# A change to a kernel

A Trainium2 kernel in raw Bass. Each change is traced through the code before it is run; then its result is given, and at the end why.

## The inputs

From the reference program:

~~~python
kernel_name = 'mk_flamingo_gated_d1_seqx_r4_f5d297'
~~~

The reference program's inputs, by name, type and shape:

~~~text
x: float32 [4, 512, 512]
ctx_512: float32 [4, 512, 128]
g_xattn: float32 [1]
g_ffn: float32 [1]
L0_xattn_W: float32 [1, 256]
L0_xattn_b: float32 [1]
L0_ffn_w1: float32 [1408, 512]
L0_ffn_w2: float32 [1408, 512]
L0_ffn_w3: float32 [512, 1408]
~~~

## The kernel

This version passes the check below. Lines that stand in the diff are not repeated here, as marked.

~~~python
from contextlib import ExitStack
import concourse.bass as bass
from concourse import mybir
ALU = mybir.AluOpType
ACT = mybir.ActivationFunctionType
F32 = mybir.dt.float32
F16 = mybir.dt.float16
AX_X = mybir.AxisListType.X
P = 128
BANK = 512
LN_EPS = 1e-5
RMS_EPS = 1e-6
QUANT_EPS = 1e-5
# ... lines 14 to 19 stand in the diff
    DC = ctx_in.shape[2]
    H = w1.shape[0]
    T = B * N // P
    TB = N // P
    KD = D // P
    KH = H // P
    CHUNKS = [(c, min(c + BANK, H)) for c in range(0, H, BANK)]
    NC = len(CHUNKS)
    WCOUNT = float(H * D)
    x_t = x.rearrange("b (t p) d -> (b t) p d", p=P)
    out_t = out.rearrange("b (t p) d -> (b t) p d", p=P)
    ctx_t = ctx_in.rearrange("b (t p) d -> b p t d", p=P)
    w_t = [w1.rearrange("(t p) d -> p t d", p=P), w2.rearrange("(t p) d -> p t d", p=P),
           w3.rearrange("(t p) h -> p t h", p=P)]
    W_ROWS = [KH, KH, KD]
    PIECES = [[(0, 3), (3, 6), (6, 9), (9, 11)], [(0, 3), (3, 6), (6, 9), (9, 11)],
              [(0, 1), (1, 2), (2, 3), (3, 4)]]
    NP = 4
    GROUPS = [(j, min(j + 2, KH)) for j in range(0, KH, 2)]
    NG = len(GROUPS)
    HALVES = [(0, 8), (8, KH)]
    es = ExitStack()
    with es:
        def sb(name, shape, dt=F32):
            return es.enter_context(nc.sbuf_tensor(name, shape, dt))
        def sem(name):
            return es.enter_context(nc.semaphore(name))
# ... lines 47 to 61 stand in the diff
        th_ring = sb("th_ring", [P, 2, D])
        x1_all = sb("x1_all", [P, T, D])
        xn_ring = sb("xn_ring", [P, 4, D])
        xqT = sb("xqT", [P, 4, KD, P], F16)
        raw_room = sb("raw_room", [P, KH * D])
        raw2 = sb("raw2", [P, KH * D])
        raw3 = sb("raw3", [P, KH * D])
        h_ring = raw_room[:, 0:3 * H].rearrange("p (s h) -> p s h", s=3)
        hqT = raw_room[:, 3 * H:4 * H].bitcast(F16).rearrange("p (s k t) -> p s k t", s=2, k=KH)
        raw = [raw_room[:, :].rearrange("p (t d) -> p t d", d=D), raw2[:, :].rearrange("p (t d) -> p t d", d=D),
               raw3[:, :].rearrange("p (t h) -> p t h", h=H)]
        raw_low = [raw_room[:, :].bitcast(F16).rearrange("p (t d u) -> p t d u", d=D, u=2)[:, :, :, 0],
                   raw2[:, :].bitcast(F16).rearrange("p (t d u) -> p t d u", d=D, u=2)[:, :, :, 0],
                   raw3[:, :].bitcast(F16).rearrange("p (t h u) -> p t h u", h=H, u=2)[:, :, :, 0]]
        wT = [sb("w1T", [P, KD, H], F16), sb("w2T", [P, KD, H], F16), sb("w3T", [P, KH, D], F16)]
        g_ring = sb("g_ring", [P, 4 * H])
        gate = g_ring[:, :].rearrange("p (s h) -> p s h", s=4)
# ... lines 79 to 120 stand in the diff
        w_in = [[sem(f"w_in{w}_{i}") for i in range(NP)] for w in range(3)]
        consts = sem("consts")
        gates_th = sem("gates_th")
        smalls_v = sem("smalls_v")
        smalls_p = sem("smalls_p")
        wj_ready = sem("wj_ready")
        t_ready = sem("t_ready")
        ctxT_ps = sem("ctxT_ps")
        ctxT_sb = sem("ctxT_sb")
        sj_ps = sem("sj_ps")
        sj_sb = sem("sj_sb")
        si_ps = sem("si_ps")
        si_sb = sem("si_sb")
# ... lines 134 to 159 stand in the diff
        out_done = sem("out_done")
        out_st = [sem(f"out_st{i}") for i in range(2)]
        block = es.enter_context(nc.Block())
        @block.sync
        def _(sp):
            def load_x(i):
                if i >= 4:
                    sp.wait_ge(x1_done, i - 3)
                sp.dma_start(x_ring[:, i % 4, :], x_t[i]).then_inc(x_in[i % 4], 16)
# ... lines 169 to 191 stand in the diff
                if t >= 2:
                    sp.wait_ge(out_done, t - 1)
                    sp.dma_start(out_t[t - 2], out_ring[:, t % 2, :]).then_inc(out_st[t % 2], 16)
            for s in range(2):
                sp.wait_ge(out_st[s], 16 * (T // 2))
        @block.gpsimd
        def _(pool):
            g = nc.gpsimd
            chain = [0]
            def link(ins):
# ... lines 202 to 288 stand in the diff
                for n, (lo, hi) in enumerate(GROUPS):
                    k = w * NG + n
                    act.wait_ge(wT_ps, k + 1)
                    m = hi - lo
                    if w < 2:
                        dst = wT[w][:, :, lo * P:hi * P]
                        src = ps_tr16[k % 2][:, 0:m * KD * P].rearrange("p (k c) -> p k c", k=KD)
                    else:
                        dst = wT[2][:, lo:hi, :]
                        src = ps_tr16[k % 2][:, 0:m * D].rearrange("p (k c) -> p k c", k=m)
                    s.activation(dst, src, ACT.Copy, bias=-OFFSET).then_inc(wT_sb, 1)
# ... lines 300 to 311 stand in the diff
                act.wait_ge(xT_ps, i + 1)
                s.activation(xqT[:, i % 4, :, :], ps_x16[:, 0:D].rearrange("p (k c) -> p k c", k=KD), ACT.Copy,
                             bias=-OFFSET).then_inc(xT_sb, 1)
            def silu(i, c):
# ... lines 316 to 327 stand in the diff
                    act.wait_ge(h_sq_done, t - 1)
                else:
                    act.wait_ge(w_abs_done, 3 * NP)
                s.activation(junk[:, t % 2, 0:H], h_ring[:, t % 3, :], ACT.Square,
                             accum_out=h_sq[:, t:t + 1]).then_inc(h_sq_done, 1)
            def evac_h(t):
                for m, (lo, hi) in enumerate(HALVES):
                    act.wait_ge(hT_ps, 2 * t + m + 1)
                    if m == 0 and t >= 2:
                        act.wait_ge(y_ps, t - 1)
# ... lines 338 to 377 stand in the diff
            v = nc.vector
            chain = [0]
            def link(ins):
# ... lines 381 to 530 stand in the diff
            def transpose_w(w):
                for n, (lo, hi) in enumerate(GROUPS):
# ... lines 533 to 539 stand in the diff
                    else:
                        blocks = [(t, j) for j in range(lo, hi) for t in range(KD)]
                    for t, d in blocks:
                        last = m.transpose(ps_tr16[k % 2][:, at:at + P], raw_low[w][:, t, d * P:(d + 1) * P], ident16[:, :])
                        at += P
                    last.then_inc(wT_ps, 1)
            xn_low = xn_ring[:, :, :].bitcast(F16).rearrange("p s (d u) -> p s d u", u=2)[:, :, :, 0]
            h_low = raw_room[:, 0:3 * H].bitcast(F16).rearrange("p (s h u) -> p s h u", s=3, u=2)[:, :, :, 0]
            def transpose_x(i):
                if i >= 1:
                    pe.wait_ge(xT_sb, i)
                pe.wait_ge(xq_done, i + 1)
                for k in range(KD):
                    last = m.transpose(ps_x16[:, k * P:(k + 1) * P], xn_low[:, i % 4, k * P:(k + 1) * P], ident16[:, :])
                last.then_inc(xT_ps, 1)
            def product(i, c, w, bank, free, done):
                n = NC * i + c
                lo, hi = CHUNKS[c]
                if n >= 2:
                    pe.wait_ge(free, n - 1)
                for k in range(KD):
                    last = m.matmul(bank[n % 2][:, 0:hi - lo], xqT[:, i % 4, k, :], wT[w][:, k, lo:hi],
                                    start=(k == 0), stop=(k == KD - 1))
                last.then_inc(done, 1)
            def gate_product(i, c):
                if c == 0:
                    pe.wait_ge(xT_sb, i + 1)
                product(i, c, 0, ps_gate, silu_done, gate_ps)
            def up_product(i, c):
                product(i, c, 1, ps_up, h_done, up_ps)
            def transpose_h(t):
                pe.wait_ge(hq_done, t + 1)
                for n, (lo, hi) in enumerate(HALVES):
                    if t >= 1:
                        pe.wait_ge(hT_sb, 2 * t - 1 + n)
                    for k in range(lo, hi):
                        last = m.transpose(ps_tr16[n][:, (k - lo) * P:(k - lo + 1) * P],
                                           h_low[:, t % 3, k * P:(k + 1) * P], ident16[:, :])
                    last.then_inc(hT_ps, 1)
            def last_product(t):
                if t >= 1:
                    pe.wait_ge(out_done, t)
                for k in range(KH):
                    if k in (0, 8):
# ... lines 584 to 612 stand in the diff
_INS = ['x', 'ctx_512', 'g_xattn', 'g_ffn', 'L0_xattn_W', 'L0_xattn_b', 'L0_ffn_w1', 'L0_ffn_w2', 'L0_ffn_w3']
_OUTS = [((4, 512, 512), 'float32')]
def kernel(**inputs):
    import numpy as _np
    import concourse.bacc as _bacc
    from concourse import mybir as _mybir
    from concourse.bass_utils import run_bass_kernel_spmd as _run
    nc = _bacc.Bacc("TRN2", target_bir_lowering=False, num_devices=1)
    arrays, args = {}, []
    for name in _INS:
        a = _np.ascontiguousarray(inputs[name])
        arrays[f"in_{name}_dram"] = a
        args.append(nc.dram_tensor(f"in_{name}_dram", a.shape, _mybir.dt.from_np(a.dtype), kind="ExternalInput").ap())
    for i, (shape, dtype) in enumerate(_OUTS):
        dt = _mybir.dt.from_np(_np.dtype(dtype))
        args.append(nc.dram_tensor(f"out_{i}_dram", shape, dt, kind="ExternalOutput").ap())
    flamingo_gated_ffn(nc, *args)
    r = _run(nc, [arrays], core_ids=[0])
    return r.results[0]["out_0_dram"]
~~~

## The check

Each version is built for the chip and then run in the instruction-level simulator with its race detector on. The run must end, and the outputs must be finite and agree with the reference within bounds. A version can fail by a data race, a semaphore race, a deadlock, NaN or inf, wrong values, a read of memory that it has not written, or a refusal by the build. The simulator fills memory that was never written with NaN and refuses most reads of bytes that still belong to an earlier tile. The race detector takes semaphore waits and drains, with what follows from them, as order. Queue order serves between TensorE's matmuls and transposes, except in the row-tile case below; on another engine it does not order a compute instruction's write after an earlier compute instruction's read, whatever the distance. It also counts as data races, when nothing orders them, two engines on one PSUM bank and 32-partition quadrant, reads included; two matmuls from different row tiles of one tiling mode into one bank and quadrant; and two Pool instructions in which different Q7 cores both read or both write the same 16 partitions, the cores being counted from each operand's start partition. A wait on an engine's compute instruction covers its earlier compute instructions. Most reads of SBUF or PSUM bytes last written under another tensor's name are refused, padding included.

## Change 1, to the kernel above

~~~diff
--- before.py
+++ after.py
@@ -14,6 +14,7 @@
 QMAX = 127.0
 OFFSET = 1536.0
 ROUND = float(2 ** 23 + 0x406600)
+PRE = 3
 AHEAD = 3
 def flamingo_gated_ffn(nc, x, ctx_in, g_xattn, g_ffn, W, b, w1, w2, w3, out):
     B, N, D = x.shape
@@ -47,15 +48,14 @@
         ident16 = sb("ident16", [P, P], F16)
         ident32 = sb("ident32", [P, P])
         ones = sb("ones", [P, P])
-        minus_half = sb("minus_half", [P, 2])
-        minus_one = sb("minus_one", [P, 1])
+        minus_half = sb("minus_half", [P, 1])
         w_cols = sb("w_cols", [P, 2])
         wj_wide = sb("wj_wide", [P, P])
         b_col = sb("b_col", [P, 1])
         g_cols = sb("g_cols", [P, 2])
         t_cols = sb("t_cols", [P, 2])
         t03 = sb("t03", [P, 1])
-        t04 = sb("t04", [P, 1])
+        t04 = sb("t04", [P, 2])
         sj_wide = sb("sj_wide", [P, B, N])
         si_half = sb("si_half", [P, T])
         x_ring = sb("x_ring", [P, 4, D])
@@ -79,42 +79,44 @@
         ctx_sb = g_ring[:, 0:T * DC].rearrange("p (t d) -> p t d", d=DC)
         ctxT = g_ring[:, T * DC:T * DC + B * N].rearrange("p (b n) -> p b n", b=B)
         junk = sb("junk", [P, 2, 3 * D], F16)
+        junk_x = sb("junk_x", [P, 2, D], F16)
         out_ring = sb("out_ring", [P, 2, D])
-        bn = sb("bn", [P, 2, T, 6])
+        bn = sb("bn", [P, T, 6])
         ln1 = sb("ln1", [P, T, 2])
-        ln2 = sb("ln2", [P, T, 2])
-        p_a = sb("p_a", [P, T])
-        p_u = sb("p_u", [P, T])
+        ln1_ve = sb("ln1_ve", [P, T])
+        ln1_r = sb("ln1_r", [P, T])
+        ln1_nu = sb("ln1_nu", [P, T])
         slope = sb("slope", [P, T])
         icept = sb("icept", [P, T])
-        p_m = sb("p_m", [P, T])
-        p_v = sb("p_v", [P, T])
+        x1_sum = sb("x1_sum", [P, T])
+        x1_sq = sb("x1_sq", [P, T])
+        x1_ve = sb("x1_ve", [P, T])
         rnorm = sb("rnorm", [P, T])
         neg_mean = sb("neg_mean", [P, T])
         x_max = sb("x_max", [P, T])
-        x_lim = sb("x_lim", [P, T])
-        x_rec = sb("x_rec", [P, T])
+        x_step = sb("x_step", [P, T])
         x_scale = sb("x_scale", [P, T])
-        gate_deq = sb("gate_deq", [P, T])
-        up_deq = sb("up_deq", [P, T])
+        deq = sb("deq", [P, T, 2])
         h_sq = sb("h_sq", [P, T])
         h_max = sb("h_max", [P, T])
         h_ms = sb("h_ms", [P, T])
         h_r = sb("h_r", [P, T])
-        h_lim = sb("h_lim", [P, T])
-        h_rec = sb("h_rec", [P, T])
+        h_floor = sb("h_floor", [P, T])
+        h_step = sb("h_step", [P, T])
         h_scale = sb("h_scale", [P, T])
+        h_norm_step = sb("h_norm_step", [P, T])
         h_deq = sb("h_deq", [P, T])
         w_abs = sb("w_abs", [P, 3, NP])
         w_tot = sb("w_tot", [P, 3])
-        w_inv = sb("w_inv", [P, 3])
-        w_ninv = sb("w_ninv", [P, 3])
+        w_step = sb("w_step", [P, 3])
+        w_neg = sb("w_neg", [P, 3])
         w_scale = sb("w_scale", [P, 3])
-        w_deq = sb("w_deq", [P, 3])
+        w3_deq = sb("w3_deq", [P, 1])
         ps = [es.enter_context(nc.psum_tensor(f"ps{i}", [P, BANK], F32)) for i in range(8)]
         ps_gate, ps_up, ps_tr, ps_x, ps_y = ps[0:2], ps[2:4], ps[4:6], ps[6], ps[7]
         ps_tr16 = [t[:, :].bitcast(F16) for t in ps_tr]
         ps_x16 = ps_x[:, :].bitcast(F16)
+        w_cols_in = sem("w_cols_in")
         small_in = sem("small_in")
         ctx_ld = [sem(f"ctx_ld{i}") for i in range(B)]
         x_in = [sem(f"x_in{i}") for i in range(4)]
@@ -134,26 +136,31 @@
         w_abs_done = sem("w_abs_done")
         w_sum_ps = sem("w_sum_ps")
         w_scaled = sem("w_scaled")
-        w_q = [sem(f"w_q{w}") for w in range(3)]
+        w_clip = sem("w_clip")
+        w_q = sem("w_q")
         wT_ps = sem("wT_ps")
         wT_sb = sem("wT_sb")
         stats1 = sem("stats1")
-        affine = sem("affine")
+        affine_done = sem("affine_done")
+        slopes = sem("slopes")
         tanh_done = sem("tanh_done")
         x1_done = sem("x1_done")
-        stats2 = sem("stats2")
+        x1_sq_done = sem("x1_sq_done")
         xn_done = sem("xn_done")
+        x_scaled = sem("x_scaled")
         xq_done = sem("xq_done")
         xT_ps = sem("xT_ps")
         xT_sb = sem("xT_sb")
-        gate_scale = sem("gate_scale")
+        deq_done = sem("deq_done")
         gate_ps = sem("gate_ps")
         silu_done = sem("silu_done")
         up_ps = sem("up_ps")
         h_done = sem("h_done")
         h_sq_done = sem("h_sq_done")
-        h_max_done = sem("h_max_done")
+        h_floored = sem("h_floored")
+        h_scaled = sem("h_scaled")
         hq_done = sem("hq_done")
+        h_deq_done = sem("h_deq_done")
         hT_ps = sem("hT_ps")
         hT_sb = sem("hT_sb")
         y_ps = sem("y_ps")
@@ -169,23 +176,28 @@
             def load_w(w):
                 for k, (lo, hi) in enumerate(PIECES[w]):
                     sp.dma_start(raw[w][:, lo:hi, :], w_t[w][:, lo:hi, :]).then_inc(w_in[w][k], 16)
+            def load_ctx(n):
+                sp.dma_start(ctx_sb[:, n * TB:(n + 1) * TB, :], ctx_t[n]).then_inc(ctx_ld[n], 16)
             w_halves = W.rearrange("o (a d) -> a d o", a=2)
-            sp.dma_start(w_cols[:, 0:1], w_halves[0]).then_inc(small_in, 16)
-            sp.dma_start(w_cols[:, 1:2], w_halves[1]).then_inc(small_in, 16)
-            sp.dma_start(b_col[:, :], b.rearrange("(o a) -> o a", o=1).broadcast_to([P, 1])).then_inc(small_in, 16)
+            sp.dma_start(w_cols[:, 0:1], w_halves[0]).then_inc(w_cols_in, 16)
+            sp.dma_start(w_cols[:, 1:2], w_halves[1]).then_inc(w_cols_in, 16)
+            load_ctx(0)
             sp.dma_start(g_cols[:, 0:1], g_xattn.rearrange("(o a) -> o a", o=1).broadcast_to([P, 1])).then_inc(small_in, 16)
             sp.dma_start(g_cols[:, 1:2], g_ffn.rearrange("(o a) -> o a", o=1).broadcast_to([P, 1])).then_inc(small_in, 16)
-            for n in range(B):
-                sp.dma_start(ctx_sb[:, n * TB:(n + 1) * TB, :], ctx_t[n]).then_inc(ctx_ld[n], 16)
+            sp.dma_start(b_col[:, :], b.rearrange("(o a) -> o a", o=1).broadcast_to([P, 1])).then_inc(small_in, 16)
             load_x(0)
             load_x(1)
             load_w(0)
             load_x(2)
             load_x(3)
+            for n in range(1, B):
+                load_ctx(n)
             load_w(1)
+            load_x(4)
+            load_x(5)
             load_w(2)
-            for i in range(4, 8):
-                load_x(i)
+            load_x(6)
+            load_x(7)
             for t in range(T + 2):
                 if t + 8 < T:
                     load_x(t + 8)
@@ -202,87 +214,105 @@
                 chain[0] += 1
                 ins.then_inc(smalls_p, 1)
                 pool.wait_ge(smalls_p, chain[0])
+            g.memset(ones[:, :], 1.0).then_inc(consts, 1)
+            link(g.memset(ident32[:, :], 0.0))
+            g.affine_select(out=ident32[:, :], in_=ident32[:, :], compare_op=ALU.not_equal, fill=1.0,
+                            base=0, pattern=[[-1, P]], channel_multiplier=1).then_inc(consts, 1)
             link(g.memset(ident16[:, :], 0.0))
-            link(g.memset(ident32[:, :], 0.0))
             g.affine_select(out=ident16[:, :], in_=ident16[:, :], compare_op=ALU.not_equal, fill=1.0,
                             base=0, pattern=[[-1, P]], channel_multiplier=1).then_inc(consts, 1)
-            g.affine_select(out=ident32[:, :], in_=ident32[:, :], compare_op=ALU.not_equal, fill=1.0,
-                            base=0, pattern=[[-1, P]], channel_multiplier=1).then_inc(consts, 1)
-            g.memset(ones[:, :], 1.0).then_inc(consts, 1)
             link(g.memset(minus_half[:, :], -0.5))
-            link(g.memset(minus_one[:, :], -1.0))
-            def normalise_x(i):
-                pool.wait_ge(stats1, i + 2)
+            def slope_x(i):
+                c = slice(i, i + 1)
+                pool.wait_ge(stats1, i + 1)
+                link(g.tensor_scalar(ln1_ve[:, c], ln1[:, c, 1], LN_EPS, None, ALU.add))
+                link(g.tensor_tensor(ln1_r[:, c], ln1_ve[:, c], minus_half[:, :], ALU.pow))
                 if i == 0:
                     pool.wait_ge(t_ready, 1)
-                c = slice(i, i + 2)
-                link(g.tensor_scalar(p_a[:, c], ln1[:, c, 1], LN_EPS, None, ALU.add))
-                link(g.tensor_tensor(p_v[:, c], p_a[:, c], minus_half[:, 0:2], ALU.pow))
-                link(g.tensor_scalar(p_u[:, c], p_v[:, c], t04[:, 0:1], None, ALU.mult))
-                link(g.tensor_scalar(slope[:, c], p_u[:, c], 1.0, None, ALU.add))
-                link(g.tensor_tensor(p_m[:, c], ln1[:, c, 0], p_u[:, c], ALU.mult))
-                link(g.tensor_scalar(icept[:, c], p_m[:, c], -1.0, t03[:, 0:1], ALU.mult, ALU.add))
-                for k in (i, i + 1):
-                    xs = x_ring[:, k % 4, :]
-                    g.tensor_scalar(xs, xs, slope[:, k:k + 1], icept[:, k:k + 1], ALU.mult, ALU.add).then_inc(affine, 1)
+                link(g.tensor_scalar(ln1_nu[:, c], ln1_r[:, c], t04[:, 1:2], None, ALU.mult))
+                g.tensor_scalar(slope[:, c], ln1_r[:, c], t04[:, 0:1], 1.0, ALU.mult, ALU.add).then_inc(slopes, 1)
+                g.tensor_scalar(icept[:, c], ln1[:, c, 0], ln1_nu[:, c], t03[:, 0:1], ALU.mult,
+                                ALU.add).then_inc(slopes, 1)
             def normalise_x1(i):
-                pool.wait_ge(stats2, i + 2)
-                c = slice(i, i + 2)
-                link(g.tensor_scalar(p_a[:, c], ln2[:, c, 1], 1.0 + RMS_EPS, RMS_EPS * LN_EPS, ALU.mult, ALU.add))
-                link(g.tensor_tensor(rnorm[:, c], p_a[:, c], minus_half[:, 0:2], ALU.pow))
-                link(g.tensor_scalar(neg_mean[:, c], ln2[:, c, 0], -1.0, None, ALU.mult))
+                c = slice(i, i + 1)
+                pool.wait_ge(x1_done, i + 1)
+                g.tensor_scalar(neg_mean[:, c], x1_sum[:, c], -1.0 / D, None, ALU.mult)
+                pool.wait_ge(x1_sq_done, i + 1)
+                link(g.tensor_scalar(x1_ve[:, c], x1_sq[:, c], (1.0 + RMS_EPS) / D ** 3, RMS_EPS * LN_EPS, ALU.mult, ALU.add))
+                link(g.tensor_tensor(rnorm[:, c], x1_ve[:, c], minus_half[:, :], ALU.pow))
                 if i >= 4:
-                    pool.wait_ge(xT_ps, i - 2)
-                for k in (i, i + 1):
-                    g.tensor_scalar(xn_ring[:, k % 4, :], x1_all[:, k, :], neg_mean[:, k:k + 1], rnorm[:, k:k + 1],
-                                    ALU.add, ALU.mult).then_inc(xn_done, 1)
-            def quantise_w(w):
-                pool.wait_ge(w_scaled, w + 1)
-                for lo, hi in PIECES[w]:
-                    v = raw[w][:, lo:hi, :]
-                    link(g.tensor_scalar(v, v, w_inv[:, w:w + 1], w_ninv[:, w:w + 1], ALU.min, ALU.max))
-                    g.tensor_scalar(v, v, w_scale[:, w:w + 1], ROUND, ALU.mult, ALU.add).then_inc(w_q[w], 1)
-            def quantise_h(t):
+                    pool.wait_ge(xT_ps, i - 3)
+                g.tensor_scalar(xn_ring[:, i % 4, :], x1_all[:, i, :], neg_mean[:, c], rnorm[:, c],
+                                ALU.add, ALU.mult).then_inc(xn_done, 1)
+            def round_x(i):
+                pool.wait_ge(x_scaled, i + 1)
+                xs = xn_ring[:, i % 4, :]
+                g.tensor_scalar(xs, xs, x_scale[:, i:i + 1], ROUND, ALU.mult, ALU.add).then_inc(xq_done, 1)
+            def round_w(w):
+                for n, (lo, hi) in enumerate(GROUPS if w < 2 else PIECES[w]):
+                    pool.wait_ge(w_clip, w * NG + n + 1)
+                    r = raw[w][:, lo:hi, :]
+                    g.tensor_scalar(r, r, w_scale[:, w:w + 1], ROUND, ALU.mult, ALU.add).then_inc(w_q, 1)
+            def floor_h(t):
                 c = slice(t, t + 1)
                 pool.wait_ge(h_sq_done, t + 1)
                 link(g.tensor_scalar(h_ms[:, c], h_sq[:, c], 1.0 / H, RMS_EPS, ALU.mult, ALU.add))
-                link(g.tensor_tensor(h_r[:, c], h_ms[:, c], minus_half[:, 0:1], ALU.pow))
-                pool.wait_ge(h_max_done, t + 1)
-                link(g.tensor_scalar(h_lim[:, c], h_max[:, c], h_r[:, c], QUANT_EPS, ALU.mult, ALU.max))
-                link(g.tensor_tensor(h_rec[:, c], h_lim[:, c], minus_one[:, 0:1], ALU.pow))
-                link(g.tensor_scalar(h_scale[:, c], h_rec[:, c], h_r[:, c], QMAX, ALU.mult, ALU.mult))
+                link(g.tensor_tensor(h_r[:, c], h_ms[:, c], minus_half[:, :], ALU.pow))
+                g.tensor_scalar(h_floor[:, c], h_ms[:, c], h_r[:, c], QUANT_EPS / QMAX, ALU.mult,
+                                ALU.mult).then_inc(h_floored, 1)
+            def round_h(t):
+                c = slice(t, t + 1)
+                pool.wait_ge(h_scaled, t + 1)
+                r = h_ring[:, t % 3, :]
+                g.tensor_scalar(r, r, h_scale[:, c], ROUND, ALU.mult, ALU.add).then_inc(hq_done, 1)
                 if t == 0:
                     pool.wait_ge(w_scaled, 3)
-                link(g.tensor_scalar(h_deq[:, c], h_lim[:, c], w_deq[:, 2:3], None, ALU.mult))
-                v = h_ring[:, t % 3, :]
-                g.tensor_scalar(v, v, h_scale[:, c], ROUND, ALU.mult, ALU.add).then_inc(hq_done, 1)
-            for i in (0, 2):
-                normalise_x(i)
-            for i in (0, 2):
+                g.tensor_scalar(h_deq[:, c], h_step[:, c], h_r[:, c], w3_deq[:, 0:1], ALU.mult,
+                                ALU.mult).then_inc(h_deq_done, 1)
+            for i in (0, 1):
+                slope_x(i)
+            for i in (0, 1):
                 normalise_x1(i)
-            normalise_x(4)
-            quantise_w(2)
+            for i in (0, 1):
+                round_x(i)
+            round_w(0)
+            for i in (2, 3):
+                slope_x(i)
+            for i in (2, 3):
+                normalise_x1(i)
+            for i in (2, 3):
+                round_x(i)
+            slope_x(4)
+            round_w(1)
             normalise_x1(4)
-            for t in range(T):
-                if t % 2 == 0 and t + 6 < T:
-                    normalise_x(t + 6)
+            slope_x(5)
+            round_w(2)
+            for t in range(T + 1):
                 if t >= 1:
-                    quantise_h(t - 1)
-                if t % 2 == 1 and t + 5 < T:
+                    round_h(t - 1)
+                if t + 4 < T:
+                    round_x(t + 4)
+                if t + 5 < T:
                     normalise_x1(t + 5)
-            quantise_h(T - 1)
+                if t + 6 < T:
+                    slope_x(t + 6)
+                if t < T:
+                    floor_h(t)
         @block.scalar
         def _(act):
             s = nc.scalar
-            act.wait_ge(small_in, 80)
-            s.activation(t_cols[:, :], g_cols[:, :], ACT.Tanh).then_inc(gates_th, 1)
+            def evac_ctx(n):
+                act.wait_ge(ctxT_ps, n + 1)
+                s.activation(ctxT[:, n, :], ps_up[0][:, :], ACT.Copy).then_inc(ctxT_sb, 1)
+                act.wait_ge(sj_ps, n + 1)
+                s.activation(sj_wide[:, n, :], ps_up[1][:, :], ACT.Copy).then_inc(sj_sb, 1)
             def sum_w(w):
                 for k, (lo, hi) in enumerate(PIECES[w]):
-                    act.wait_ge(w_in[w][k], 16)
-                    v = raw[w][:, lo:hi, :]
                     n = w * NP + k
                     if n >= 2:
                         act.wait_ge(w_abs_done, n - 1)
+                    act.wait_ge(w_in[w][k], 16)
+                    v = raw[w][:, lo:hi, :]
                     j = junk[:, n % 2, 0:(hi - lo) * v.shape[2]].rearrange("p (t d) -> p t d", t=hi - lo)
                     s.activation(j, v, ACT.Abs, accum_out=w_abs[:, w, k:k + 1]).then_inc(w_abs_done, 1)
             def evac_w(w):
@@ -300,12 +330,22 @@
             def score(i):
                 if i >= 2:
                     act.wait_ge(x1_done, i - 1)
-                if i == 0:
-                    act.wait_ge(si_sb, 1)
                 if i % TB == 0:
                     act.wait_ge(sj_sb, i // TB + 1)
+                if i == 0 or i == TB:
+                    act.wait_ge(si_sb, i // TB + 1)
                 s.activation(th_ring[:, i % 2, :], sj_wide[:, i // TB, :], ACT.Tanh, bias=si_half[:, i:i + 1],
                              scale=0.5).then_inc(tanh_done, 1)
+            def affine_x(i):
+                act.wait_ge(slopes, 2 * i + 2)
+                xs = x_ring[:, i % 4, :]
+                s.activation(xs, xs, ACT.Identity, bias=icept[:, i:i + 1], scale=slope[:, i:i + 1]).then_inc(affine_done, 1)
+            def deviations(i):
+                act.wait_ge(x1_done, i + 1)
+                if i >= 2:
+                    act.wait_ge(x1_sq_done, i - 1)
+                s.activation(junk_x[:, i % 2, :], x1_all[:, i, :], ACT.Square, bias=x1_sum[:, i:i + 1],
+                             scale=-float(D), accum_out=x1_sq[:, i:i + 1]).then_inc(x1_sq_done, 1)
             def evac_x(i):
                 if i >= 4:
                     act.wait_ge(up_ps, NC * (i - 3))
@@ -316,12 +356,12 @@
                 n = NC * i + c
                 lo, hi = CHUNKS[c]
                 if c == 0:
-                    act.wait_ge(gate_scale, i + 1)
+                    act.wait_ge(deq_done, min(i + 1, PRE) if i < PRE else i + 2)
                 if i >= 4:
                     act.wait_ge(h_done, n - 4 * NC + 1)
                 act.wait_ge(gate_ps, n + 1)
                 s.activation(gate[:, i % 4, lo:hi], ps_gate[n % 2][:, 0:hi - lo], ACT.Silu,
-                             scale=gate_deq[:, i:i + 1]).then_inc(silu_done, 1)
+                             scale=deq[:, i, 0:1]).then_inc(silu_done, 1)
             def square(t):
                 act.wait_ge(h_done, NC * (t + 1))
                 if t >= 2:
@@ -338,40 +378,66 @@
                     s.activation(hqT[:, t % 2, lo:hi, :],
                                  ps_tr16[m][:, 0:(hi - lo) * P].rearrange("p (k c) -> p k c", k=hi - lo), ACT.Copy,
                                  bias=-OFFSET).then_inc(hT_sb, 1)
-            for n in range(B):
-                act.wait_ge(ctxT_ps, n + 1)
-                s.activation(ctxT[:, n, :], ps_tr[n % 2][:, :], ACT.Copy).then_inc(ctxT_sb, 1)
-            for n in range(B):
-                act.wait_ge(sj_ps, n + 1)
-                s.activation(sj_wide[:, n, :], ps_gate[n % 2][:, :], ACT.Copy).then_inc(sj_sb, 1)
+            act.wait_ge(consts, 1)
+            s.activation(junk_x[:, 1, 0:1], ones[:, 0:1], ACT.Silu).then_inc(gates_th, 1)
+            act.wait_ge(small_in, 48)
+            act.wait_ge(gates_th, 1)
+            s.activation(t_cols[:, :], g_cols[:, :], ACT.Tanh).then_inc(gates_th, 1)
+            evac_ctx(0)
             score(0)
             score(1)
+            affine_x(0)
+            affine_x(1)
+            deviations(0)
+            deviations(1)
             sum_w(0)
+            evac_x(0)
+            evac_x(1)
             score(2)
             score(3)
-            for i in range(4):
-                evac_x(i)
             evac_w(0)
+            affine_x(2)
+            affine_x(3)
+            for c in range(NC):
+                silu(0, c)
+            deviations(2)
+            deviations(3)
+            for c in range(NC):
+                silu(1, c)
             sum_w(1)
-            for i in range(AHEAD):
-                for c in range(NC):
-                    silu(i, c)
+            evac_ctx(1)
+            evac_ctx(2)
+            evac_ctx(3)
+            evac_x(2)
+            evac_x(3)
+            for c in range(NC):
+                silu(2, c)
             score(4)
+            affine_x(4)
             evac_w(1)
+            deviations(4)
+            sum_w(2)
             score(5)
-            sum_w(2)
-            evac_w(2)
             for t in range(T):
-                for c in range(NC):
-                    if t + AHEAD < T:
-                        silu(t + AHEAD, c)
+                if t + 5 < T:
+                    affine_x(t + 5)
+                if t + AHEAD < T:
+                    silu(t + AHEAD, 0)
+                if t + 5 < T:
+                    deviations(t + 5)
+                if t + AHEAD < T:
+                    silu(t + AHEAD, 1)
                 if t + 4 < T:
                     evac_x(t + 4)
                 if t >= 1:
                     evac_h(t - 1)
+                if t + AHEAD < T:
+                    silu(t + AHEAD, 2)
                 square(t)
                 if t + 6 < T:
                     score(t + 6)
+                if t == 0:
+                    evac_w(2)
             evac_h(T - 1)
         @block.vector
         def _(dve):
@@ -381,150 +447,148 @@
                 chain[0] += 1
                 ins.then_inc(smalls_v, 1)
                 dve.wait_ge(smalls_v, chain[0])
-            def moments(src, dst, part, done):
-                link(v.bn_stats(part, src))
-                v.bn_aggr(dst, part).then_inc(done, 1)
             def stats_x(i):
                 dve.wait_ge(x_in[i % 4], 16 * (i // 4 + 1))
-                moments(x_ring[:, i % 4, :], ln1[:, i, :], bn[:, 0, i, :], stats1)
+                link(v.bn_stats(bn[:, i, :], x_ring[:, i % 4, :]))
+                v.bn_aggr(ln1[:, i, :], bn[:, i, :]).then_inc(stats1, 1)
             def make_x1(i):
-                dve.wait_ge(affine, i + 1)
+                dve.wait_ge(affine_done, i + 1)
                 dve.wait_ge(tanh_done, i + 1)
-                ins = v.scalar_tensor_tensor(out=x1_all[:, i, :], in0=th_ring[:, i % 2, :], scalar=t03[:, 0:1],
-                                             in1=x_ring[:, i % 4, :], op0=ALU.mult, op1=ALU.add)
-                ins.then_inc(x1_done, 1)
-                dve.wait_ge(x1_done, i + 1)
-                moments(x1_all[:, i, :], ln2[:, i, :], bn[:, 1, i, :], stats2)
-            def quantise_x(i):
-                for k in (i, i + 1):
-                    dve.wait_ge(xn_done, k + 1)
-                    ins = v.tensor_reduce(out=x_max[:, k:k + 1], in_=xn_ring[:, k % 4, :], axis=AX_X, op=ALU.max,
-                                          apply_absolute_value=True)
-                link(ins)
-                c = slice(i, i + 2)
-                link(v.tensor_scalar(x_lim[:, c], x_max[:, c], QUANT_EPS, None, ALU.max))
-                link(v.reciprocal(x_rec[:, c], x_lim[:, c]))
-                link(v.tensor_scalar(x_scale[:, c], x_rec[:, c], QMAX, None, ALU.mult))
-                for k in (i, i + 1):
-                    xs = xn_ring[:, k % 4, :]
-                    v.tensor_scalar(xs, xs, x_scale[:, k:k + 1], ROUND, ALU.mult, ALU.add).then_inc(xq_done, 1)
+                v.scalar_tensor_tensor(out=x1_all[:, i, :], in0=th_ring[:, i % 2, :], scalar=t03[:, 0:1],
+                                       in1=x_ring[:, i % 4, :], op0=ALU.mult, op1=ALU.add,
+                                       accum_out=x1_sum[:, i:i + 1]).then_inc(x1_done, 1)
+            def scale_x(i):
+                c = slice(i, i + 1)
+                dve.wait_ge(xn_done, i + 1)
+                link(v.tensor_reduce(out=x_max[:, c], in_=xn_ring[:, i % 4, :], axis=AX_X, op=ALU.max,
+                                     apply_absolute_value=True))
+                link(v.tensor_scalar(x_step[:, c], x_max[:, c], 1.0 / QMAX, QUANT_EPS / QMAX, ALU.mult, ALU.max))
+                v.reciprocal(x_scale[:, c], x_step[:, c]).then_inc(x_scaled, 1)
             def scale_w(w):
                 dve.wait_ge(w_sum_ps, w + 1)
                 link(v.reduce_sum(w_tot[:, w:w + 1], ps_y[:, w * NP:(w + 1) * NP], AX_X))
-                link(v.tensor_scalar(w_inv[:, w:w + 1], w_tot[:, w:w + 1], 1.0 / WCOUNT, QUANT_EPS, ALU.mult, ALU.max))
-                link(v.reciprocal(w_scale[:, w:w + 1], w_inv[:, w:w + 1]))
+                link(v.tensor_scalar(w_step[:, w:w + 1], w_tot[:, w:w + 1], 1.0 / WCOUNT, QUANT_EPS, ALU.mult, ALU.max))
                 if w == 2:
-                    link(v.tensor_scalar(w_deq[:, 2:3], w_inv[:, 2:3], 1.0 / QMAX, t_cols[:, 1:2], ALU.mult, ALU.mult))
-                else:
-                    link(v.tensor_scalar(w_deq[:, w:w + 1], w_inv[:, w:w + 1], 1.0 / QMAX, None, ALU.mult))
-                v.tensor_scalar(w_ninv[:, w:w + 1], w_inv[:, w:w + 1], -1.0, None, ALU.mult).then_inc(w_scaled, 1)
+                    v.tensor_scalar(w3_deq[:, 0:1], w_step[:, 2:3], t_cols[:, 1:2], None, ALU.mult)
+                v.reciprocal(w_scale[:, w:w + 1], w_step[:, w:w + 1])
+                v.tensor_scalar(w_neg[:, w:w + 1], w_step[:, w:w + 1], -1.0, None, ALU.mult).then_inc(w_scaled, 1)
                 dve.wait_ge(w_scaled, w + 1)
-            def quantise_w(w):
-                for lo, hi in GROUPS:
+            def clip_w(w):
+                for lo, hi in (GROUPS if w < 2 else PIECES[w]):
                     r = raw[w][:, lo:hi, :]
-                    link(v.tensor_scalar(r, r, w_inv[:, w:w + 1], w_ninv[:, w:w + 1], ALU.min, ALU.max))
-                    v.tensor_scalar(r, r, w_scale[:, w:w + 1], ROUND, ALU.mult, ALU.add).then_inc(w_q[w], 1)
-            def scale_gate(i):
-                v.tensor_scalar(gate_deq[:, i:i + 1], x_lim[:, i:i + 1], w_deq[:, 0:1], None,
-                                ALU.mult).then_inc(gate_scale, 1)
-            def scale_up(i):
-                link(v.tensor_scalar(up_deq[:, i:i + 1], x_lim[:, i:i + 1], w_deq[:, 1:2], None, ALU.mult))
+                    v.tensor_scalar(r, r, w_step[:, w:w + 1], w_neg[:, w:w + 1], ALU.min, ALU.max).then_inc(w_clip, 1)
+            def dequant(i, lo, hi):
+                v.tensor_scalar(deq[:, i, lo:hi], w_step[:, lo:hi], x_step[:, i:i + 1], None, ALU.mult).then_inc(deq_done, 1)
             def hidden(t, c):
                 n = NC * t + c
                 lo, hi = CHUNKS[c]
                 if c == 0 and t >= 3:
                     dve.wait_ge(hT_ps, 2 * (t - 2))
+                if c == 0:
+                    dve.wait_ge(deq_done, max(t + 2, PRE + 1))
                 dve.wait_ge(silu_done, n + 1)
                 dve.wait_ge(up_ps, n + 1)
                 v.scalar_tensor_tensor(out=h_ring[:, t % 3, lo:hi], in0=ps_up[n % 2][:, 0:hi - lo],
-                                       scalar=up_deq[:, t:t + 1], in1=gate[:, t % 4, lo:hi], op0=ALU.mult,
+                                       scalar=deq[:, t, 1:2], in1=gate[:, t % 4, lo:hi], op0=ALU.mult,
                                        op1=ALU.mult).then_inc(h_done, 1)
-            def max_h(t):
+            def scale_h(t):
+                c = slice(t, t + 1)
                 dve.wait_ge(h_done, NC * (t + 1))
-                v.tensor_reduce(out=h_max[:, t:t + 1], in_=h_ring[:, t % 3, :], axis=AX_X, op=ALU.max,
-                                apply_absolute_value=True).then_inc(h_max_done, 1)
+                link(v.tensor_reduce(out=h_max[:, c], in_=h_ring[:, t % 3, :], axis=AX_X, op=ALU.max,
+                                     apply_absolute_value=True))
+                dve.wait_ge(h_floored, t + 1)
+                link(v.tensor_scalar(h_step[:, c], h_max[:, c], 1.0 / QMAX, h_floor[:, c], ALU.mult, ALU.max))
+                v.reciprocal(h_scale[:, c], h_step[:, c]).then_inc(h_scaled, 1)
             def finish(t):
                 if t >= 2:
                     dve.wait_ge(out_st[t % 2], 16 * (t // 2))
-                if t == 0:
-                    dve.wait_ge(hq_done, 1)
+                dve.wait_ge(h_deq_done, t + 1)
                 dve.wait_ge(y_ps, t + 1)
                 v.scalar_tensor_tensor(out=out_ring[:, t % 2, :], in0=ps_y[:, :], scalar=h_deq[:, t:t + 1],
                                        in1=x1_all[:, t, :], op0=ALU.mult, op1=ALU.add).then_inc(out_done, 1)
-            dve.wait_ge(consts, 3)
-            dve.wait_ge(small_in, 80)
+            dve.wait_ge(consts, 1)
+            dve.wait_ge(w_cols_in, 32)
             v.tensor_scalar(wj_wide[:, :], ones[:, :], w_cols[:, 1:2], None, ALU.mult).then_inc(wj_ready, 1)
-            dve.wait_ge(gates_th, 1)
-            link(v.tensor_scalar(t03[:, :], t_cols[:, 0:1], 0.3, None, ALU.mult))
-            v.tensor_scalar(t04[:, :], t_cols[:, 0:1], 0.4, None, ALU.mult).then_inc(t_ready, 1)
+            dve.wait_ge(gates_th, 2)
+            v.tensor_scalar(t03[:, :], t_cols[:, 0:1], 0.3, None, ALU.mult)
+            v.tensor_scalar(t04[:, 0:1], t_cols[:, 0:1], 0.4, None, ALU.mult)
+            v.tensor_scalar(t04[:, 1:2], t_cols[:, 0:1], -0.4, None, ALU.mult).then_inc(t_ready, 1)
+            dve.wait_ge(t_ready, 1)
             stats_x(0)
             stats_x(1)
             dve.wait_ge(si_ps, 1)
-            v.tensor_scalar(si_half[:, :], ps_y[:, 64:64 + T], b_col[:, 0:1], 0.5, ALU.add, ALU.mult).then_inc(si_sb, 1)
+            v.tensor_scalar(si_half[:, 0:TB], ps_y[:, 64:64 + TB], b_col[:, 0:1], 0.5, ALU.add, ALU.mult).then_inc(si_sb, 1)
             make_x1(0)
             make_x1(1)
+            scale_x(0)
+            scale_x(1)
+            scale_w(0)
+            clip_w(0)
             stats_x(2)
             stats_x(3)
-            quantise_x(0)
+            dve.wait_ge(x_scaled, 2)
+            dequant(0, 0, 1)
+            dequant(1, 0, 1)
             make_x1(2)
             make_x1(3)
-            quantise_x(2)
-            scale_w(0)
-            quantise_w(0)
-            for i in range(AHEAD):
-                scale_gate(i)
+            scale_x(2)
+            scale_x(3)
+            dve.wait_ge(x_scaled, 4)
+            dequant(2, 0, 1)
             stats_x(4)
+            scale_w(1)
+            clip_w(1)
+            v.tensor_scalar(deq[:, 0:PRE, 1], x_step[:, 0:PRE], w_step[:, 1:2], None, ALU.mult).then_inc(deq_done, 1)
+            dequant(3, 0, 2)
+            dve.wait_ge(si_ps, 2)
+            v.tensor_scalar(si_half[:, TB:T], ps_y[:, 64 + TB:64 + T], b_col[:, 0:1], 0.5, ALU.add,
+                            ALU.mult).then_inc(si_sb, 1)
+            make_x1(4)
             stats_x(5)
-            scale_w(1)
-            quantise_w(1)
-            make_x1(4)
-            make_x1(5)
+            scale_x(4)
+            dve.wait_ge(x_scaled, 5)
+            dequant(4, 0, 2)
             scale_w(2)
+            clip_w(2)
             for t in range(T):
-                if t + AHEAD < T:
-                    scale_gate(t + AHEAD)
-                scale_up(t)
-                hidden(t, 0)
                 if t >= 2:
                     finish(t - 2)
+                if t + 5 < T:
+                    make_x1(t + 5)
+                hidden(t, 0)
+                if t + 6 < T:
+                    stats_x(t + 6)
                 hidden(t, 1)
-                if t % 2 == 0 and t + 6 < T:
-                    stats_x(t + 6)
-                    stats_x(t + 7)
+                if t + 5 < T:
+                    scale_x(t + 5)
                 hidden(t, 2)
-                max_h(t)
-                if t % 2 == 0 and t + 4 < T:
-                    quantise_x(t + 4)
-                if t + 6 < T:
-                    make_x1(t + 6)
+                if t + 5 < T:
+                    dequant(t + 5, 0, 2)
+                scale_h(t)
             finish(T - 2)
             finish(T - 1)
         @block.tensor
         def _(pe):
             m = nc.tensor
-            pe.wait_ge(consts, 3)
-            for n in range(B):
+            def cross_scores(n):
                 pe.wait_ge(ctx_ld[n], 16)
-                if n >= 2:
-                    pe.wait_ge(ctxT_sb, n - 1)
+                if n >= 1:
+                    pe.wait_ge(ctxT_sb, n)
                 for k in range(TB):
-                    last = m.transpose(ps_tr[n % 2][:, k * P:(k + 1) * P], ctx_sb[:, n * TB + k, :], ident32[:, :])
+                    last = m.transpose(ps_up[0][:, k * P:(k + 1) * P], ctx_sb[:, n * TB + k, :], ident32[:, :])
                 last.then_inc(ctxT_ps, 1)
-            pe.wait_ge(wj_ready, 1)
-            for n in range(B):
                 pe.wait_ge(ctxT_sb, n + 1)
-                if n >= 2:
-                    pe.wait_ge(sj_sb, n - 1)
-                m.matmul(ps_gate[n % 2][:, :], wj_wide[:, :], ctxT[:, n, :], start=True, stop=True).then_inc(sj_ps, 1)
-            for i in range(T):
-                last = m.matmul(ps_y[:, 64 + i:65 + i], ctxT[:, i // TB, (i % TB) * P:(i % TB + 1) * P],
-                                w_cols[:, 0:1], start=True, stop=True)
-            last.then_inc(si_ps, 1)
+                if n >= 1:
+                    pe.wait_ge(sj_sb, n)
+                m.matmul(ps_up[1][:, :], wj_wide[:, :], ctxT[:, n, :], start=True, stop=True).then_inc(sj_ps, 1)
+                for i in range(n * TB, (n + 1) * TB):
+                    last = m.matmul(ps_y[:, 64 + i:65 + i], ctxT[:, n, (i % TB) * P:(i % TB + 1) * P],
+                                    w_cols[:, 0:1], start=True, stop=True)
+                return last
             def sum_w(w):
                 pe.wait_ge(w_abs_done, NP * (w + 1))
-                if w == 0:
-                    pe.wait_ge(si_sb, 1)
-                else:
+                pe.wait_ge(si_sb, min(w + 1, 2))
+                if w >= 1:
                     pe.wait_ge(w_scaled, w)
                 m.matmul(ps_y[:, w * NP:(w + 1) * NP], ones[:, :], w_abs[:, w, :], start=True,
                          stop=True).then_inc(w_sum_ps, 1)
@@ -533,7 +597,7 @@
                     k = w * NG + n
                     if k >= 2:
                         pe.wait_ge(wT_sb, k - 1)
-                    pe.wait_ge(w_q[w], n + 1 if w < 2 else NP)
+                    pe.wait_ge(w_q, k + 1 if w < 2 else 2 * NG + NP)
                     at = 0
                     if w < 2:
                         blocks = [(t, d) for d in range(KD) for t in range(lo, hi)]
@@ -584,29 +648,44 @@
                         pe.wait_ge(hT_sb, 2 * t + 1 + k // 8)
                     last = m.matmul(ps_y[:, :], hqT[:, t % 2, k, :], wT[2][:, k, :], start=(k == 0), stop=(k == KH - 1))
                 last.then_inc(y_ps, 1)
-            for i in range(4):
-                transpose_x(i)
+            pe.wait_ge(consts, 3)
+            pe.wait_ge(wj_ready, 1)
+            cross_scores(0).then_inc(si_ps, 1)
+            transpose_x(0)
+            transpose_x(1)
             sum_w(0)
             transpose_w(0)
             pe.wait_ge(wT_sb, NG)
-            for i in range(AHEAD):
+            for i in (0, 1):
                 for c in range(NC):
                     gate_product(i, c)
+            pe.wait_ge(w_scaled, 1)
+            for n in range(1, B):
+                last = cross_scores(n)
+            last.then_inc(si_ps, 1)
+            transpose_x(2)
+            transpose_x(3)
+            for c in range(NC):
+                gate_product(2, c)
             sum_w(1)
             transpose_w(1)
             sum_w(2)
-            transpose_w(2)
-            pe.wait_ge(wT_sb, 3 * NG)
-            pe.wait_ge(w_scaled, 3)
+            pe.wait_ge(wT_sb, 2 * NG)
             for t in range(T):
                 for c in range(NC):
+                    if c == 2:
+                        if t + 4 < T:
+                            transpose_x(t + 4)
+                        if t >= 1:
+                            transpose_h(t - 1)
                     if t + AHEAD < T:
                         gate_product(t + AHEAD, c)
                     up_product(t, c)
-                if t + 4 < T:
-                    transpose_x(t + 4)
-                if t >= 1:
-                    transpose_h(t - 1)
+                if t == 0:
+                    pe.wait_ge(w_scaled, 3)
+                    transpose_w(2)
+                    pe.wait_ge(wT_sb, 3 * NG)
+                else:
                     last_product(t - 1)
             transpose_h(T - 1)
             last_product(T - 1)
~~~

### Trace

1. Hunks in order. Constants: `PRE = 3`. Buffers: `minus_half` is one column, `t04` is two; new are `junk_x` (F16), `ln1_*`, `x1_sum`, `x1_sq`, `x1_ve`, `x_step`, `deq`, `h_floor`, `h_step`, `h_norm_step`, `w_step`, `w_neg`, `w3_deq`. Semaphores: new `w_cols_in`, `w_clip`, `slopes`, `affine_done`, `x1_sq_done`, `x_scaled`, `deq_done`, `h_floored`, `h_scaled`, `h_deq_done`; `w_q` is now single. SP: the load order changes, context 0 right after `w_cols`. Pool: slopes per tile, rounding of x, w and h. ACT: affine, deviations, per-batch context evacuation through `ps_up`. DVE: accumulated sums, weight clipping, `dequant`, and `si_half` in two parts. PE: `cross_scores(n)`, new waits in `sum_w`, products re-ordered.

2. Shapes: B=4, N=512, D=512, so T=16, TB=4, KD=4; the eleven rows in `PIECES` give KH=11, H=1408, NC=3, NG=6. The space growth is `junk_x` (2 KiB per partition) and small columns less the removed ones.

3. Does `deq_done` count correctly? `dequant(0)`, `dequant(1)`, `dequant(2)` give 3, the PRE-wide write 4, `dequant(3)` 5, `dequant(4)` 6, and loop trip t gives 7+t, ending at 17 after t=10. `silu(i, 0)` waits for i+1 below 3 and i+2 from 3 on: i=3 needs 5, i=4 needs 6, i=15 needs 17. `hidden(t, 0)` waits for `max(t + 2, PRE + 1)`: 4 at t=0, 5 at t=3, 17 at t=15. Each value falls exactly on the producing write.

4. Do the weight counts agree? `clip_w` gives 6, 12, then 4 more, 16. `round_w` waits for `w * NG + n + 1`: 1..6, 7..12, 13..16. `w_q` reaches 16, and `transpose_w(2)` waits for `2 * NG + NP` = 16. That closes.

5. Small inputs: `w_cols_in` gets two DMAs, 32; `small_in` three, 48; the waits name the full totals. `consts` increments come after ones, ident32 and ident16, all on Pool's compute instructions in that order, so the first value means ones. The PE waits for 3. `gates_th` is 1 after the Silu preload and 2 after Tanh; DVE waits for 2. These close.

6. Could `ps_y` see two engines at once? `cross_scores(0)` writes columns 64 to 67 and DVE reads them after `dve.wait_ge(si_ps, 1)`. `sum_w(0)` waits for `si_sb` 1 before it writes columns 0 to 3. Before batches 1 to 3 PE has `pe.wait_ge(w_scaled, 1)`, which follows DVE's reduction of those columns. The second read of scores must then be over before `sum_w(1)` writes the same bank; the line for that is `pe.wait_ge(si_sb, min(w + 1, 2))`, which is 2 for w=1. The bank is kept apart, so the question moves to who supplies that 2.

7. Producers of `si_sb`: only two instructions increment it, both on DVE. The first is `v.tensor_scalar(si_half[:, 0:TB], ...)` after `si_ps` 1. The second is `v.tensor_scalar(si_half[:, TB:T], ...)`. Is the second reached before anything that depends on `sum_w(1)`? DVE's printed order after `dequant(2, 0, 1)` is `stats_x(4)`, `scale_w(1)`, `clip_w(1)`, the PRE-wide `deq` write, `dequant(3, 0, 2)`, `dve.wait_ge(si_ps, 2)`, then the second `si_half`.

8. `scale_w(1)` begins with `dve.wait_ge(w_sum_ps, w + 1)`, a wait for 2. `w_sum_ps` is incremented only by `sum_w` on PE, at its closing matmul: 1 from `sum_w(0)`, 2 from `sum_w(1)`. PE's `sum_w(1)` issues that matmul only after `wait_ge(w_abs_done, 8)`, `wait_ge(si_sb, 2)` and `wait_ge(w_scaled, 1)`. So PE waits for the second `si_half` and DVE, ahead of that instruction in its own queue, waits for PE's `sum_w(1)`. The Trainium skill states on the PSUM page that the vector queue is strict FIFO, so `si_half` cannot overtake `scale_w(1)`.

9. Could PE pass the wait by an earlier value? `si_sb` stands at 1 after the first part, and no other engine increments it. Could `w_sum_ps` reach 2 otherwise? `sum_w(2)` is later on PE behind `transpose_w(1)`. Neither escape exists, so the cycle holds on every schedule.

10. Does execution reach that place? ACT runs `evac_ctx(0)`, scores, `affine_x(0)`, `deviations(0)`, `sum_w(0)`; Pool runs slopes and `normalise_x1`; DVE runs `scale_x(0)`, `scale_w(0)`, `clip_w(0)`; PE transposes groups and issues gate products. ACT's `sum_w(1)` comes before `evac_ctx(1)`, while PE's `cross_scores(1)` waits only for `ctxT_sb` 1 and `w_scaled` 1, so these finish. `evac_x(2)` and `silu(2, c)` need xq 3 and `deq_done` 3, both issued before the block. Then ACT's `score(4)` also waits for `si_sb` 2 and stops too. All compute engines end up waiting.

11. A second concern is earlier in time. `deviations` computes Square with scale -512 and bias `x1_sum`, that is 512² times the squared deviation, and writes to `junk_x` in F16. A deviation above about 0.5 exceeds 65504, so the discarded F16 element may overflow. The ScalarE tables page of the Trainium skill says that the accumulator output adds the fp32 results, so `x1_sq` = D³·var stays finite, and `(1.0 + RMS_EPS) / D ** 3` restores the variance. `junk_x` is never read. Whether an infinity in a discarded buffer is reported is not settled by the printed lines; it is a possible earlier report.

12. Other reuse: `ps_up[0]` and `ps_up[1]` are guarded by `ctxT_sb` and `sj_sb` within the batches; the first `up_product` follows `sum_w(2)`, well behind. `xn_ring` reuse waits for `xT_ps` i-3, the transpose of the slot's earlier tile. `finish` is guarded by `h_deq_done`. No further fault is needed.

13. Weighing: the cycle between `pe.wait_ge(si_sb, 2)` in `sum_w(1)` and `dve.wait_ge(w_sum_ps, 2)` in `scale_w(1)` is certain on every schedule. The F16 overflow is only possible as a reported failure. The forecast is that the run stops in a deadlock before any output is stored.

Verdict before the run: it deadlocks (chance of passing: 4 in 100).

### Result

The version failed with a data race.

~~~text
RaceCondition: Single-core race (core 0)
WRITE(g_ring) without proper synchronization with prior op WRITE(g_ring) that updates ctx_ld1 to 16, but this WRITE only waited on ctx_ld1 >= 0. The prior op is SDMA packets on HWDGE queue of SP (qSPDynamicHW) engines 0,1,2,3,4,5,6,7,8,9,10,11,12,13,14,15 (#14 on engine 0).
Prior Instruction I-66 :  SP DMACopy out=[dt.float32@g_ring_set+512:[[5632, 128], [128, 4], [1, 128]]] in=[dt.float32@in_ctx_512_dram_set+65536:[[128, 128], [16384, 4], [1, 128]]] queue=qSPDynamicHW mode=Copy oob_is_err=True cce_op=AluOpType.bypass single_packet=False ant_dge_precooked=True  update:S[ctx_ld1]+=16
Current Instruction I-705 : ACT Activation wait:S[gate_ps]>=2 out=[dt.float32@g_ring_set+512:[[5632, 128], [1, 512]]] in=[dt.float32@ps1_set:[[512, 128], [1, 512]], 0, dt.float32@deq_set:[[32, 128], [1, 1]], 0] func=ActivationFunctionType.Silu  update:S[silu_done]++1
~~~

## Trying a fix

The message sets `silu(0, 1)` (I-705, after `gate_ps` 2) against the DMA of context 1 (I-66): both write `g_ring` columns 512 to 1023, and ACT holds no order after `ctx_ld1`. `gate` lies over `ctx_sb` (0 to 2047) and `ctxT` (2048 to 4095). The change runs the gate products and `silu` of tiles 0 to 2 around `cross_scores(1)` to `(3)`, so a wait alone would let gates destroy contexts and be destroyed. A repair needs other room: `x1_all` tiles 8 to 15 hold exactly 4096 columns and stay idle until `make_x1(8)`, after DVE's `si_ps` 2 wait. Independently, steps 7 to 9 found a true cycle this race hid: with `sum_w(1)` waiting for `si_sb` 2, the second `si_half` must precede `scale_w(1)`.

~~~diff
--- before.py
+++ after.py
@@ -77,6 +77,6 @@
         g_ring = sb("g_ring", [P, 4 * H])
         gate = g_ring[:, :].rearrange("p (s h) -> p s h", s=4)
-        ctx_sb = g_ring[:, 0:T * DC].rearrange("p (t d) -> p t d", d=DC)
-        ctxT = g_ring[:, T * DC:T * DC + B * N].rearrange("p (b n) -> p b n", b=B)
+        ctx_sb = x1_all[:, 8:12, :].rearrange("p s (u d) -> p (s u) d", d=DC)
+        ctxT = x1_all[:, 12:16, :]
         junk = sb("junk", [P, 2, 3 * D], F16)
         junk_x = sb("junk_x", [P, 2, D], F16)
@@ -537,11 +537,11 @@
             dequant(2, 0, 1)
             stats_x(4)
+            dve.wait_ge(si_ps, 2)
+            v.tensor_scalar(si_half[:, TB:T], ps_y[:, 64 + TB:64 + T], b_col[:, 0:1], 0.5, ALU.add,
+                            ALU.mult).then_inc(si_sb, 1)
             scale_w(1)
             clip_w(1)
             v.tensor_scalar(deq[:, 0:PRE, 1], x_step[:, 0:PRE], w_step[:, 1:2], None, ALU.mult).then_inc(deq_done, 1)
             dequant(3, 0, 2)
-            dve.wait_ge(si_ps, 2)
-            v.tensor_scalar(si_half[:, TB:T], ps_y[:, 64 + TB:64 + T], b_col[:, 0:1], 0.5, ALU.add,
-                            ALU.mult).then_inc(si_sb, 1)
             make_x1(4)
             stats_x(5)
~~~

Gates and contexts no longer share bytes, and no space is added. The wait for `si_ps` 2 covers PE's reads and, through its waits, the DMAs and ACT's `ctxT` writes before `make_x1(8)`. PE can supply `si_ps` 2 without `scale_w(1)`, so `sum_w(1)` then gets `si_sb` 2. The new view merges two adjacent dimensions, as `x_t` does. The remaining risk is a later fault that the early stop hid; counts and queue orders through the first trips close. Chance of passing: 77 in 100.

The patched version passed the check.

The run confirms the two hunks together; neither ran alone, so the `si_half` move rests on the trace's cycle, and the patched version was not run on a chip. The patch cures the fault: contexts and gates no longer share bytes. It gives up the second `si_half` after `clip_w(1)`: DVE now waits for `si_ps` 2 before `scale_w(1)`. `cross_scores(1)` to `(3)` could instead precede the gate products, against the change's order, if ACT's `evac_ctx(1)` to `(3)` also moved ahead of `silu(0, c)`; that was not run, and the cycle would still need a cure such as the `si_half` move.

## Why change 1 failed

The check's rule decides: a write by a DMA and a write by ACT to the same bytes need a semaphore order. Before the change PE waited on every `ctx_ld[n]` and used all contexts before any gate product, and `silu` waits for that product.

A chip would be harmed, by the code (not run). PE's sixth gate product waits for `silu_done` 4, so `silu(0, 1)` is over before `cross_scores(1)` reads those columns. Batch 1's context is replaced by gate values, or a late DMA spoils the gate. As this version stands, the cycle of steps 7 to 9 would then stop it before `hidden` reads a gate or any output is stored.

The trace in hindsight. No step visited `g_ring`. Step 12 closed "Other reuse" after `ps_up`, `xn_ring` and `finish`, and step 10 let `cross_scores(1)` finish without asking what its input columns held. The unchanged `gate` and `ctx_sb` lines, with `silu(0, c)` ahead of `evac_ctx(1)`, showed the overlap.

Step 10 also says that `cross_scores(1)` "waits only for `ctxT_sb` 1 and `w_scaled` 1"; it waits for `ctx_ld[1]`, `sj_sb` 1 and later `ctxT_sb` 2 too.

The cycle of steps 7 to 9 holds by the printed lines, but lies after the race, so step 13 ranked it wrongly as first; no run reached it. The patched version does not have it. Step 11's `junk_x` is kept in the patched version, which passed, so no report came from it.

To carry over. When a change moves the last reads or writes of one view later, or the first write of another view earlier, list every other view of the same buffer and check that its first write is still ordered after them. A certain deadlock ranks first only if no fault lies earlier on the way to it.
